# Kept-attention phase: private copy of the late tiles' softmax shifts, and its hand-over between the Vector and Scalar engines

A Trainium2 kernel in raw Bass, reviewed for correctness before it was run.

## The reference

~~~python
import numpy as np
import jax
import jax.numpy as jnp
def _softmax(x, axis=-1):
    return jax.nn.softmax(x, axis=axis)
def _gelu(x):
    return jax.nn.gelu(x, approximate=True)
def _silu(x):
    return jax.nn.silu(x)
def _sigmoid(x):
    return jax.nn.sigmoid(x)
def _layernorm(x, axis=-1, eps=1e-05):
    m = jnp.mean(x, axis=axis, keepdims=True)
    v = jnp.var(x, axis=axis, keepdims=True)
    return (x - m) / jnp.sqrt(v + eps)
def _scatter_add(tgt, idx, src, axis=0):
    return tgt.at[idx].add(src)
def _segment_sum(src, seg, n):
    return jax.ops.segment_sum(src, seg, n)
kernel_name = 'mk_lm_tower_d2_tok_ids4096_r4_b8214f'
def setup_inputs(seed: int=0):
    np.random.seed(seed)
    _w = jnp.asarray
    def _rec_inputs():
        import jax
        import jax.numpy as jnp
        _rk = jax.random.key(seed)
        x = jax.random.randint(jax.random.fold_in(_rk, 1), (2, 1024), 0, 12564, jnp.int32)
        return x
    x = _rec_inputs()
    def _L0_tok_setup():
        import jax, jax.numpy as jnp
        import numpy as np
        VOCAB = 50257
        C = 8
        B, T = (4, 1024)
        key = jax.random.key(seed)
        k1, k2, k3 = jax.random.split(key, 3)
        token_ids = jax.random.randint(k1, (B, T), 0, VOCAB)
        dim_embedding = jax.random.normal(k2, (VOCAB, C), dtype=jnp.float32)
        compatibility = jax.random.normal(k3, (C, C), dtype=jnp.float32) * 0.1
        return {'token_ids': token_ids, 'dim_embedding': dim_embedding, 'compatibility': compatibility}
    _L0_tok_all = _L0_tok_setup()
    _L0_tok_in = {k: v for k, v in _L0_tok_all.items() if k in ('dim_embedding', 'compatibility')}
    del _L0_tok_all
    def _L0_attn_setup():
        import jax, jax.numpy as jnp
        import numpy as np
        DIM = 1024
        NUM_HEAD = 32
        NUM_KV_HEAD = 8
        ROPE_THETA = 10000.0
        B, T = (2, 512)
        def apply_rope(x, start_pos=0, theta=ROPE_THETA):
            d = x.shape[-1]
            half = d // 2
            inv_freq = 1.0 / theta ** (jnp.arange(0, half, dtype=jnp.float32) / half)
            pos = jnp.arange(x.shape[1], dtype=jnp.float32) + start_pos
            ang = pos[:, None] * inv_freq[None, :]
            cos = jnp.cos(ang)[None, :, None, :]
            sin = jnp.sin(ang)[None, :, None, :]
            x1, x2 = (x[..., :half], x[..., half:])
            return jnp.concatenate([x1 * cos - x2 * sin, x1 * sin + x2 * cos], axis=-1)
        key = jax.random.key(seed)
        ks = jax.random.split(key, 5)
        scale = 0.02
        X = jax.random.normal(ks[0], (B, T, DIM), dtype=jnp.float32)
        Wq = jax.random.normal(ks[1], (DIM, DIM), dtype=jnp.float32) * scale
        Wk = jax.random.normal(ks[2], (DIM, DIM // NUM_HEAD * NUM_KV_HEAD), dtype=jnp.float32) * scale
        Wv = jax.random.normal(ks[3], (DIM, DIM // NUM_HEAD * NUM_KV_HEAD), dtype=jnp.float32) * scale
        Wo = jax.random.normal(ks[4], (DIM, DIM), dtype=jnp.float32) * scale
        return {'X': X, 'Wq': Wq, 'Wk': Wk, 'Wv': Wv, 'Wo': Wo}
    _L0_attn_all = _L0_attn_setup()
    _L0_attn_in = {k: v for k, v in _L0_attn_all.items() if k in ('Wq', 'Wk', 'Wv', 'Wo')}
    del _L0_attn_all
    def _L0_ffn_setup():
        import jax, jax.numpy as jnp
        import numpy as np
        R = 16
        NUM_EXPERTS = 8
        TOP_K = 2
        LORA_ALPHA = 32
        SCALING = LORA_ALPHA / R
        key = jax.random.key(seed)
        ks = jax.random.split(key, 6)
        d_in, d_out = (1024, 1024)
        x = jax.random.normal(ks[0], (4, 512, d_in), dtype=jnp.float32)
        W_base = jax.random.normal(ks[1], (d_out, d_in), dtype=jnp.float32) * 0.02
        b_base = jax.random.normal(ks[2], (d_out,), dtype=jnp.float32) * 0.02
        W_router = jax.random.normal(ks[3], (NUM_EXPERTS, d_in), dtype=jnp.float32) * 0.01
        A = jax.random.normal(ks[4], (NUM_EXPERTS, R, d_in), dtype=jnp.float32) * 0.02
        B = jax.random.normal(ks[5], (NUM_EXPERTS, d_out, R), dtype=jnp.float32) * 0.02
        return {'x': x, 'W_base': W_base, 'b_base': b_base, 'W_router': W_router, 'A': A, 'B': B}
    _L0_ffn_all = _L0_ffn_setup()
    _L0_ffn_in = {k: v for k, v in _L0_ffn_all.items() if k in ('W_base', 'b_base', 'W_router', 'A', 'B')}
    del _L0_ffn_all
    def _L1_attn_setup():
        import jax, jax.numpy as jnp
        import numpy as np
        H = 32
        HKV = 8
        D = 1024
        HD = D // H
        S = 256
        MASK_OUT = 0.9
        MIN_REMAIN = 128
        THETA = 10000.0
        def rope_tables(seq_len, hd):
            inv_freq = 1.0 / THETA ** (jnp.arange(0, hd, 2, dtype=jnp.float32) / hd)
            t = jnp.arange(seq_len, dtype=jnp.float32)
            freqs = jnp.outer(t, inv_freq)
            emb = jnp.concatenate([freqs, freqs], axis=-1)
            return (jnp.cos(emb), jnp.sin(emb))
        def rotate_half(x):
            x1, x2 = jnp.split(x, 2, axis=-1)
            return jnp.concatenate([-x2, x1], axis=-1)
        def apply_rope(x, cos, sin):
            return x * cos + rotate_half(x) * sin
        key = jax.random.key(seed)
        k0, k1, k2, k3, k4 = jax.random.split(key, 5)
        hidden_states = jax.random.normal(k0, (1, S, D), jnp.float32)
        Wq = jax.random.normal(k1, (D, D), jnp.float32) * 0.02
        Wk = jax.random.normal(k2, (HKV * HD, D), jnp.float32) * 0.02
        Wv = jax.random.normal(k3, (HKV * HD, D), jnp.float32) * 0.02
        Wo = jax.random.normal(k4, (D, D), jnp.float32) * 0.02
        return {'hidden_states': hidden_states, 'Wq': Wq, 'Wk': Wk, 'Wv': Wv, 'Wo': Wo}
    _L1_attn_all = _L1_attn_setup()
    _L1_attn_in = {k: v for k, v in _L1_attn_all.items() if k in ('Wq', 'Wk', 'Wv', 'Wo')}
    del _L1_attn_all
    def _L1_ffn_setup():
        import jax, jax.numpy as jnp
        import numpy as np
        ALPHA = 32
        R = 16
        SCALING = ALPHA / R
        key = jax.random.key(seed)
        k1, k2, k3, k4 = jax.random.split(key, 4)
        B_, S, D = (4, 512, 1024)
        H, r, O = (8, R, 1024)
        x = jax.random.normal(k1, (B_, S, D), dtype=jnp.float32)
        A = jax.random.normal(k2, (H, r, D), dtype=jnp.float32) * 0.02
        Bm = jax.random.normal(k3, (H, O, r), dtype=jnp.float32) * 0.02
        Wr = jax.random.normal(k4, (H, D), dtype=jnp.float32) * 0.02
        br = jnp.zeros((H,), dtype=jnp.float32)
        return {'x': x, 'A': A, 'B': Bm, 'Wr': Wr, 'br': br}
    _L1_ffn_all = _L1_ffn_setup()
    _L1_ffn_in = {k: v for k, v in _L1_ffn_all.items() if k in ('A', 'B', 'Wr', 'br')}
    del _L1_ffn_all
    return {'x': x, 'L0_tok_dim_embedding': _L0_tok_in['dim_embedding'], 'L0_tok_compatibility': _L0_tok_in['compatibility'], 'L0_attn_Wq': _L0_attn_in['Wq'], 'L0_attn_Wk': _L0_attn_in['Wk'], 'L0_attn_Wv': _L0_attn_in['Wv'], 'L0_attn_Wo': _L0_attn_in['Wo'], 'L0_ffn_W_base': _L0_ffn_in['W_base'], 'L0_ffn_b_base': _L0_ffn_in['b_base'], 'L0_ffn_W_router': _L0_ffn_in['W_router'], 'L0_ffn_A': _L0_ffn_in['A'], 'L0_ffn_B': _L0_ffn_in['B'], 'L1_attn_Wq': _L1_attn_in['Wq'], 'L1_attn_Wk': _L1_attn_in['Wk'], 'L1_attn_Wv': _L1_attn_in['Wv'], 'L1_attn_Wo': _L1_attn_in['Wo'], 'L1_ffn_A': _L1_ffn_in['A'], 'L1_ffn_B': _L1_ffn_in['B'], 'L1_ffn_Wr': _L1_ffn_in['Wr'], 'L1_ffn_br': _L1_ffn_in['br']}
def reference(x, L0_tok_dim_embedding, L0_tok_compatibility, L0_attn_Wq, L0_attn_Wk, L0_attn_Wv, L0_attn_Wo, L0_ffn_W_base, L0_ffn_b_base, L0_ffn_W_router, L0_ffn_A, L0_ffn_B, L1_attn_Wq, L1_attn_Wk, L1_attn_Wv, L1_attn_Wo, L1_ffn_A, L1_ffn_B, L1_ffn_Wr, L1_ffn_br):
    import jax
    import jax.numpy as jnp
    def _L0_tok_ref(token_ids, dim_embedding, compatibility):
        import jax, jax.numpy as jnp
        import numpy as np
        VOCAB = 50257
        C = 8
        B, T = (4, 1024)
        dim_probs = jax.nn.softmax(dim_embedding[token_ids], axis=-1)
        compat = jnp.einsum('btc,cd,bsd->bts', dim_probs, compatibility, dim_probs)
        mask_bias = jax.nn.sigmoid(compat) * 2 - 1
        return mask_bias
    def _L0_attn_ref(X, Wq, Wk, Wv, Wo):
        import jax, jax.numpy as jnp
        import numpy as np
        DIM = 1024
        NUM_HEAD = 32
        NUM_KV_HEAD = 8
        ROPE_THETA = 10000.0
        B, T = (2, 512)
        def apply_rope(x, start_pos=0, theta=ROPE_THETA):
            d = x.shape[-1]
            half = d // 2
            inv_freq = 1.0 / theta ** (jnp.arange(0, half, dtype=jnp.float32) / half)
            pos = jnp.arange(x.shape[1], dtype=jnp.float32) + start_pos
            ang = pos[:, None] * inv_freq[None, :]
            cos = jnp.cos(ang)[None, :, None, :]
            sin = jnp.sin(ang)[None, :, None, :]
            x1, x2 = (x[..., :half], x[..., half:])
            return jnp.concatenate([x1 * cos - x2 * sin, x1 * sin + x2 * cos], axis=-1)
        Bs, Ts, C = X.shape
        H, Hkv = (NUM_HEAD, NUM_KV_HEAD)
        dh = C // H
        G = H // Hkv
        Q = apply_rope((X @ Wq).reshape(Bs, Ts, H, dh))
        K = apply_rope((X @ Wk).reshape(Bs, Ts, Hkv, dh))
        V = (X @ Wv).reshape(Bs, Ts, Hkv, dh)
        Qh = Q.transpose(0, 2, 1, 3).reshape(Bs, Hkv, G, Ts, dh)
        Kh = K.transpose(0, 2, 1, 3)
        Vh = V.transpose(0, 2, 1, 3)
        scores = jnp.einsum('bkgtd,bksd->bkgts', Qh, Kh) / jnp.sqrt(jnp.float32(dh))
        causal = jnp.tril(jnp.ones((Ts, Ts), dtype=bool))
        scores = jnp.where(causal[None, None, None], scores, -jnp.inf)
        attn = jax.nn.softmax(scores, axis=-1)
        out = jnp.einsum('bkgts,bksd->bkgtd', attn, Vh)
        out = out.reshape(Bs, H, Ts, dh).transpose(0, 2, 1, 3).reshape(Bs, Ts, C)
        return out @ Wo
    def _L0_ffn_ref(x, W_base, b_base, W_router, A, B):
        import jax, jax.numpy as jnp
        import numpy as np
        R = 16
        NUM_EXPERTS = 8
        TOP_K = 2
        LORA_ALPHA = 32
        SCALING = LORA_ALPHA / R
        orig_shape = x.shape
        d_in = x.shape[-1]
        x_flat = x.reshape(-1, d_in)
        logits = x_flat @ W_router.T
        probs = jax.nn.softmax(logits, axis=-1)
        topk_probs, topk_idx = jax.lax.top_k(probs, TOP_K)
        topk_probs = topk_probs / jnp.sum(topk_probs, axis=-1, keepdims=True)
        onehot = jax.nn.one_hot(topk_idx, NUM_EXPERTS, dtype=x.dtype)
        combine = jnp.einsum('nk,nke->ne', topk_probs, onehot)
        h = jnp.einsum('nd,erd->ner', x_flat, A)
        hw = h * combine[:, :, None]
        expert_out = jnp.einsum('ner,eor->no', hw, B) * SCALING
        base_out = x_flat @ W_base.T + b_base
        out = base_out + expert_out
        return out.reshape(*orig_shape[:-1], W_base.shape[0])
    def _L1_attn_ref(hidden_states, Wq, Wk, Wv, Wo):
        import jax, jax.numpy as jnp
        import numpy as np
        H = 32
        HKV = 8
        D = 1024
        HD = D // H
        S = 256
        MASK_OUT = 0.9
        MIN_REMAIN = 128
        THETA = 10000.0
        def rope_tables(seq_len, hd):
            inv_freq = 1.0 / THETA ** (jnp.arange(0, hd, 2, dtype=jnp.float32) / hd)
            t = jnp.arange(seq_len, dtype=jnp.float32)
            freqs = jnp.outer(t, inv_freq)
            emb = jnp.concatenate([freqs, freqs], axis=-1)
            return (jnp.cos(emb), jnp.sin(emb))
        def rotate_half(x):
            x1, x2 = jnp.split(x, 2, axis=-1)
            return jnp.concatenate([-x2, x1], axis=-1)
        def apply_rope(x, cos, sin):
            return x * cos + rotate_half(x) * sin
        B, Sq, Dm = hidden_states.shape
        dtype = hidden_states.dtype
        neg = jnp.finfo(dtype).min
        q = (hidden_states @ Wq.T).reshape(B, Sq, H, HD).transpose(0, 2, 1, 3)
        k = (hidden_states @ Wk.T).reshape(B, Sq, HKV, HD).transpose(0, 2, 1, 3)
        v = (hidden_states @ Wv.T).reshape(B, Sq, HKV, HD).transpose(0, 2, 1, 3)
        rep = H // HKV
        k = jnp.repeat(k, rep, axis=1)
        v = jnp.repeat(v, rep, axis=1)
        cos, sin = rope_tables(Sq, HD)
        qr = apply_rope(q, cos, sin)
        kr = apply_rope(k, cos, sin)
        draft = jnp.einsum('bhqd,bhkd->bhqk', qr, kr)
        qi = jnp.arange(Sq)
        ki = jnp.arange(Sq)
        causal_future = qi[:, None] < ki[None, :]
        draft = draft + jnp.where(causal_future, neg, jnp.asarray(0.0, dtype))
        num_remain = max(min(Sq, MIN_REMAIN), Sq - int(Sq * MASK_OUT))
        _, draft_indices = jax.lax.top_k(draft, num_remain)
        mask = jnp.full((B, H, Sq, Sq), neg, dtype)
        b_idx = jnp.arange(B)[:, None, None, None]
        h_idx = jnp.arange(H)[None, :, None, None]
        s_idx = jnp.arange(Sq)[None, None, :, None]
        mask = mask.at[b_idx, h_idx, s_idx, draft_indices].set(0.0)
        mask = jnp.where(causal_future[None, None, :, :], neg, mask)
        scores = jnp.einsum('bhqd,bhkd->bhqk', qr, kr) / np.sqrt(HD).astype(np.float32) + mask
        attn = jax.nn.softmax(scores, axis=-1)
        out = jnp.einsum('bhqk,bhkd->bhqd', attn, v)
        out = out.transpose(0, 2, 1, 3).reshape(B, Sq, Dm)
        return out @ Wo.T
    def _L1_ffn_ref(x, A, B, Wr, br):
        import jax, jax.numpy as jnp
        import numpy as np
        ALPHA = 32
        R = 16
        SCALING = ALPHA / R
        H = A.shape[0]
        router_logits = jnp.einsum('bsd,hd->bsh', x, Wr) + br
        scores = H * jax.nn.softmax(router_logits, axis=-1)
        low = jnp.einsum('bsd,hrd->bshr', x, A)
        out = jnp.einsum('bshr,hor,bsh->bso', low, B, scores)
        return SCALING * out
    h = _L0_tok_ref(x, L0_tok_dim_embedding, L0_tok_compatibility)
    h = h + _L0_attn_ref(_layernorm(h, axis=-1), L0_attn_Wq, L0_attn_Wk, L0_attn_Wv, L0_attn_Wo)
    h = h + _L0_ffn_ref(_layernorm(h, axis=-1), L0_ffn_W_base, L0_ffn_b_base, L0_ffn_W_router, L0_ffn_A, L0_ffn_B)
    h = h + _L1_attn_ref(_layernorm(h, axis=-1), L1_attn_Wq, L1_attn_Wk, L1_attn_Wv, L1_attn_Wo)
    h = h + _L1_ffn_ref(_layernorm(h, axis=-1), L1_ffn_A, L1_ffn_B, L1_ffn_Wr, L1_ffn_br)
    return h
_drawn_inputs = setup_inputs
def setup_inputs(seed=0):
    import zlib
    import numpy as np
    out = dict(_drawn_inputs(seed))
    spreads = {'L1_ffn_br': (0.0, 0.278)}
    factors = {'L1_attn_Wq': 4.054, 'L1_attn_Wk': 4.584}
    for name, (base, spread) in spreads.items():
        noise = np.random.default_rng([zlib.crc32(name.encode()), seed]).standard_normal(out[name].shape)
        drawn = base * np.exp(spread * noise) if base else spread * noise
        out[name] = jnp.asarray(drawn.astype(out[name].dtype))
    for name, factor in factors.items():
        out[name] = (out[name] * factor).astype(out[name].dtype)
    return out
~~~

## The kernel before

This version failed with a data race:

~~~text
RaceCondition: Single-core race (core 0)
WRITE(a1_shift) without proper synchronization with prior op READ(a1_shift) which is Activation instruction #1392, but this WRITE is only synchronized with Activation instructions through #1374.
Prior Instruction I-12736 : ACT Activation wait:S[a1_masked]>=1 out=[dt.float32@a1_prob_set+4736:[[18432, 128], [1, 256]], dt.float32@a1_total_set+9:[[32, 128], [1, 1]]] in=[dt.float32@a1_prob_set+4736:[[18432, 128], [1, 256]], dt.float32@a1_shift_set+9:[[32, 128], [1, 1]], 1, 0] func=ActivationFunctionType.Exp  update:S[a1_late_done]++1
Current Instruction I-15223 : DVE TensorScalarPtr out=[dt.float32@a1_shift_set:[[32, 128], [1, 16]]] in=[dt.float32@a1_top_set:[[32, 128], [1, 16]], -1] op0=AluOpType.mult reverse0=False op1=AluOpType.bypass reverse1=False apply_transpose=False is_tensor_scalar_addr=False is_scalar_tensor_tensor=False is_tensor_tensor_scan=False negate_second_output=False 
~~~

Parts that the change does not touch are left out, as marked.

~~~python
from contextlib import ExitStack
from itertools import count
import concourse.bass as bass
from concourse import mybir
ALU = mybir.AluOpType
ACT = mybir.ActivationFunctionType
AX_X = mybir.AxisListType.X
F32 = mybir.dt.float32
BF16 = mybir.dt.bfloat16
I32 = mybir.dt.int32
U32 = mybir.dt.uint32
ds = bass.ds
P = 128
B = 2
T = 1024
D = 1024
NT = B * T // P
TT = T // P
KD = D // P
H = 32
HKV = 8
G = H // HKV
DH = D // H
HALF = DH // 2
QK = (H + HKV) * DH
QKV = QK + HKV * DH
NQK = QK // P
SPLITS = 3
Q_PARTS = ((0, 0, 0, 1), (1, 2, 1, 2))
K_PARTS = ((0, 1, 2, 0), (1, 0, 2, 1))
BANK = 512
C = 8
NE = 8
R = 16
ER = NE * R
SCALE = float(DH) ** -0.5
EPS = 1e-5
LORA = 2.0
KEEP = 128
AIM = KEEP - 3.5
MASKED = -1e18
TAKEN = -3e38
SEG = TT * (TT + 1) // 2 * P
NS = 2 * (TT - 1)
PASSES = 5
WIDE = 2.0 ** 116
STEEP = 2.0 ** 64
ALL_KEPT = -1e17
# ... lines 49 to 83 left out
def token_map(nc, ids, embedding, compat, const, h_dram):
    with ExitStack() as ctx:
        sb = lambda n, s, d=F32: ctx.enter_context(nc.sbuf_tensor(n, s, d))
        ps = lambda n, s: ctx.enter_context(nc.psum_tensor(n, s, F32))
        sem = lambda n: ctx.enter_context(nc.semaphore(n))
# ... lines 89 to 176 left out
NUMBERS = count()
# ... lines 178 to 185 left out
def project(nc, tag, w_in, use, w_dram, const, h_dram, qk_dram, v_dram):
    with ExitStack() as ctx:
        sb = lambda n, s, d=F32: ctx.enter_context(nc.sbuf_tensor(tag + n, s, d))
        ps = lambda n, s: ctx.enter_context(nc.psum_tensor(tag + n, s, F32))
        sem = lambda n: ctx.enter_context(nc.semaphore(tag + n))
# ... lines 191 to 205 left out
        ps_qk = ctx.enter_context(nc.psum_tensor(tag + "ps_qk", [P, 3, 2 * BANK], BF16))
# ... lines 207 to 212 left out
        TURNS = chunks(SPLITS * QK, 2 * BANK)
        NQ = len(TURNS)
# ... lines 215 to 434 left out
def attention(nc, const, qk_dram, v_dram, o_dram):
    GROUPS = B * HKV
    LOOPS = GROUPS // 2
    PAIRED = ((7, 0), (6, 1), (5, 2), (4, 3))
    UPG = len(PAIRED)
    UNITS = 2 * UPG
    SPU = 2 * G
    STEPS = UNITS * SPU
    WIDE = TT + 1
    SHARES = {i: [(0, i + 1)] if i < 4 else [(0, (i + 1) // 2), ((i + 1) // 2, i + 1 - (i + 1) // 2)] for i in range(TT)}
    CPU = sum(G * len(SHARES[i]) for i in PAIRED[0])
    CHUNKS = UNITS * CPU
    LOADED = 16 * 17
# ... lines 448 to 456 left out
    PLAN = plan()
    with ExitStack() as ctx:
        sb = lambda n, s, d=F32: ctx.enter_context(nc.sbuf_tensor("a0_" + n, s, d))
        ps = lambda n, s: ctx.enter_context(nc.psum_tensor("a0_" + n, s, F32))
        sem = lambda n: ctx.enter_context(nc.semaphore("a0_" + n))
# ... lines 462 to 466 left out
        probT = sb("probT", [P, 2, G, WIDE * P])
        shift = sb("shift", [P, 4])
        total, inv = sb("total", [P, 2, SPU]), sb("inv", [P, 2, SPU])
        inv_wide = sb("inv_wide", [P, 2, SPU * DH])
# ... lines 471 to 487 left out
        with nc.Block() as block:
# ... lines 489 to 579 left out
            def _(act):
                def body(at, first, last):
                    def exps(s):
# ... lines 583 to 590 left out
                        nc.scalar.activation(prob[:, s % 2, 0:w], ps_s[:, s % 2, 0:w], ACT.Exp,
                                             bias=shift[:, s % 4:s % 4 + 1],
                                             accum_out=total[:, u % 2, j:j + 1]).then_inc(exp_done, 1)
                    def evac(s):
# ... lines 595 to 617 left out
            def _(dve):
                dve.wait_ge(const_in, 32)
                nc.vector.tensor_copy(ident_b[:, :], ident[:, :])
                nc.vector.tensor_copy(bias_b[:, :], bias_f[:, :]).then_inc(const_ready, 1)
                def body(at, first, last):
                    def maxima(s):
                        u, i, m, mine = PLAN[s % STEPS]
                        dve.wait_ge(s_done, at(STEPS, s + 1))
                        c = s % 4
                        nc.vector.tensor_reduce(shift[:, c:c + 1], ps_s[:, s % 2, 0:(i + 1) * P], AX_X, ALU.max,
                                                negate=True).then_inc(shift_ready, 1)
                    def evac(s):
                        u, i, m, mine = PLAN[s]
                        for n, a, w in mine:
                            if n % 2 == 1:
                                dve.wait_ge(t_done, at(CHUNKS, n + 1))
                                wait_met(dve, pv_done, at(UNITS, u - 1))
                                c = (column(i, u) + a) * P
                                nc.vector.tensor_copy(probT[:, u % 2, m, c:c + w * P],
                                                      ps_t[:, n % 2, 0:w * P]).then_inc(probT_dve, 1)
                    def invert(u):
                        dve.wait_ge(exp_done, at(STEPS, (u + 1) * SPU))
                        nc.vector.reciprocal(inv[:, u % 2, :], total[:, u % 2, :]).then_inc(inv_ready, 1)
                    def normalise(u):
                        x = u % UNITS // UPG
                        high, low = PAIRED[u % UPG]
                        dve.wait_ge(invT_ready, at(UNITS, u + 1))
                        nc.vector.tensor_tensor(
                            o[:, x, :].rearrange("p (i c) -> p i c", c=P)[:, low:high + 1:high - low, :],
                            ps_o[:, u % 2, 0:2 * P].rearrange("p (i c) -> p i c", c=P),
                            invT[:, u % 2, :].rearrange("p (i c) -> p i c", c=P), ALU.mult).then_inc(o_ready, 1)
                    if first:
                        maxima(0)
                    for s in range(STEPS):
                        if s + 1 < STEPS or not last:
                            maxima(s + 1)
                        evac(s)
                        if s % SPU == 0 and not (first and s < SPU):
                            invert(s // SPU - 1)
                        if s % SPU == 3 and not (first and s < SPU):
                            normalise(s // SPU - 1)
                    if last:
                        invert(UNITS - 1)
                        normalise(UNITS - 1)
                over_pairs(dve, body)
def kept_attention(nc, const, qk_dram, v_dram, o_dram):
    PAIRS = B * H // 2
    PPG = G // 2
    TILES = [(m, i) for m in range(2) for i in range(TT)]
    RANKED = [(m, i) for m, i in TILES if i]
    CH = [(n, m, i, a, w) for n, (m, i, a, w) in enumerate(
        (m, i, a, w) for m, i in TILES for a, w in chunks((i + 1) * P))]
    NC = len(CH)
    EARLY = [n for n, (m, i) in enumerate(TILES) if m == 0 or i == 0]
    LATE = [n for n, (m, i) in enumerate(TILES) if m == 1 and i]
    NE0, NL = len(EARLY), len(LATE)
    with ExitStack() as ctx:
        sb = lambda n, s, d=F32: ctx.enter_context(nc.sbuf_tensor("a1_" + n, s, d))
        ps = lambda n, s: ctx.enter_context(nc.psum_tensor("a1_" + n, s, F32))
        sem = lambda n: ctx.enter_context(nc.semaphore("a1_" + n))
        ident, bias_f = sb("ident", [P, P]), sb("bias_f", [P, P])
        ident_b, bias_b = sb("ident_b", [P, P], BF16), sb("bias_b", [P, P], BF16)
        table = sb("table", [P, 5, NS])
        iota = sb("iota", [P, 8])
        q, k, v = sb("q", [P, 2, G, T], BF16), sb("k", [P, 2, T], BF16), sb("v", [P, TT * DH])
        x = sb("x", [P, 2, 2 * SEG])
        prob = sb("prob", [P, 2, 2 * SEG])
        probT = sb("probT", [P, 2, T])
        o = sb("o", [P, TT, G * DH])
        sign, last = sb("sign", [P, SEG], FP8), sb("last", [P, 2 * SEG], FP8)
        below = sb("below", [P, 2, T])
        top, shift = sb("top", [P, 2, 2 * TT]), sb("shift", [P, 2, 2 * TT])
        total, inv = sb("total", [P, 2, 2 * TT]), sb("inv", [P, 2 * TT])
        stats, mv = sb("stats", [P, NS, 6]), sb("mv", [P, NS, 2])
        var, var_h, tmp, rs, dev = (sb(n, [P, NS]) for n in ("var", "var_h", "tmp", "rs", "dev"))
        state = sb("state", [P, 2, 4, NS])
        bracket = sb("bracket", [P, 2, 2, 2, NS])
        side = sb("side", [P, 2, NS], I32)
        span, new, open_ = sb("span", [P, 2, NS]), sb("new", [P, NS]), sb("open", [P, NS], I32)
        miss, miss2 = sb("miss", [P, NS]), sb("miss2", [P, NS])
        over, off_aim, steep = sb("over", [P, NS]), sb("off_aim", [P, NS]), sb("steep", [P, NS])
        rank, nine = sb("rank", [P, NS]), sb("nine", [P, NS, 9])
        hot, pick = sb("hot", [P, NS, 8]), sb("pick", [P, NS, 8])
        limit, follow = sb("limit", [P, NS]), sb("follow", [P, NS])
        fail, failT = sb("fail", [P, 32]), sb("failT", [P, 32])
        fail2, fail2T, flag, any_flag = sb("fail2", [P, 32]), sb("fail2T", [P, 32]), sb("flag", [P, 32], I32), sb("any", [P, 1], I32)
        quadrants = sb("quadrants", [1, 4], I32)
        best, floor = sb("best", [P, 8]), sb("floor", [P, 1])
        ps_s, ps_t, ps_o = ps("ps_s", [P, 2, 2 * BANK]), ps("ps_t", [P, 3, BANK]), ps("ps_o", [P, 2 * TT, DH])
        const_in, const_ready = sem("const_in"), sem("const_ready")
        qk_in, v_in, o_out = sem("qk_in"), sem("v_in"), sem("o_out")
        s_done, x_ready = sem("s_done"), sem("x_ready")
        t_ready, signs_done = sem("t_ready"), sem("signs_done")
        exp_done, prob_ready = sem("exp_done"), sem("prob_ready")
        limit_ready, masked, late_done = sem("limit_ready"), sem("masked"), sem("late_done")
        turn_done, probT_ready, pv_done, o_ready = sem("turn_done"), sem("probT_ready"), sem("pv_done"), sem("o_ready")
        def ps_seg(m, i):
            return m * SEG + off(i)
        def stages(s):
            return dict(score=s + 1 < PAIRS, search=0 <= s < PAIRS, keep=0 <= s - 1 < PAIRS, value=0 <= s - 2 < PAIRS)
        ALL = dict(score=True, search=True, keep=True, value=True)
        FIRST_LOOP, LOOPS = 4, (PAIRS - 6) // 2
        def over_slots(eng, slot):
            for s in range(-1, FIRST_LOOP):
                slot(s, s % 2, stages(s))
            with eng.Fori(0, LOOPS) as r:
                for c in (0, 1):
                    slot(r * 2 + (FIRST_LOOP + c), c, ALL)
            for s in range(FIRST_LOOP + 2 * LOOPS, PAIRS + 2):
                slot(s, s % 2, stages(s))
        def share(seq, part, parts):
            return seq[len(seq) * part // parts:len(seq) * (part + 1) // parts]
        with nc.Block() as block:
            @block.sync
            def _(sp):
                sp.dma_start(ident[:, :], const["ident"]).then_inc(const_in, 16)
                sp.dma_start(bias_f[:, :], const["causal"]).then_inc(const_in, 16)
                sp.dma_start(table[:, :, :], const["search"].rearrange("p (a n) -> p a n", a=5)).then_inc(const_in, 16)
                sp.dma_start(iota[:, :], const["iota"][:, 0:8]).then_inc(const_in, 16)
                load_queries_keys(sp, 0, q[:, :, :, :], k[:, :, :], qk_dram, qk_in)
                load_values(sp, 0, v[:, :], v_dram, v_in)
                def load_next(g):
                    load_queries_keys(sp, g + 1, q[:, :, :, :], k[:, :, :], qk_dram, qk_in,
                                      lambda: wait_alone(sp, s_done, g * (4 * TT) + 4 * TT, const_in, 64))
                def group(g, ahead, more):
                    if ahead:
                        load_next(g + 1)
                    store_outputs(sp, g, o[:, :, :], o_dram, o_out,
                                  lambda: wait_alone(sp, o_ready, g * PPG + PPG, const_in, 64))
                    wait_alone(sp, o_out, g * 16 + 16, const_in, 64)
                    if more:
                        load_values(sp, g + 1, v[:, :], v_dram, v_in)
                load_next(0)
                with sp.Fori(0, B * HKV - 2) as g:
                    group(g, True, True)
                group(B * HKV - 2, False, True)
                group(B * HKV - 1, False, False)
            @block.tensor
            def _(pe):
                pe.wait_ge(const_ready, 1)
                def slot(s, par, st):
                    def scores(n):
# ... lines 760 to 785 left out
                                                  v[:, b * DH:(b + 1) * DH], start=(b == 0), stop=(b == i))
                        mm.then_inc(pv_done, 1)
                    if st["value"]:
                        if par == 0:
                            pe.wait_ge(v_in, (s - 2) * 8 + 16)
                        pe.wait_ge(prob_ready, (s - 2) * (TT - 1) + (TT - 1))
                        if not (isinstance(s, int) and s == 2):
                            pe.wait_ge(o_ready, s - 2)
                        for n in range(2 * TT):
                            if n == LATE[0]:
                                pe.wait_ge(late_done, (s - 2) * NL + NL)
                            for c in CH:
                                if c[1:3] == TILES[n]:
                                    turn(*c)
                            if n:
                                values(n - 1)
                        values(2 * TT - 1)
                    if st["score"]:
                        for n in range(2 * TT):
                            scores(n)
                over_slots(pe, slot)
            @block.scalar
            def _(act):
                def slot(s, par, st):
                    def evac(n, m, i, a, w):
                        tile = TILES.index((m, i))
                        act.wait_ge(turn_done, (s - 2) * NC + (n + 1))
                        nc.scalar.copy(probT[:, tile % 2, a:a + w], ps_t[:, n % 3, 0:w]).then_inc(probT_ready, 1)
                    EVAC_PASSES = 2
                    counted = [sum(2 + i for _, i in (RANKED * EVAC_PASSES)[:k]) + 20 * (k // NS)
                               for k in range(EVAC_PASSES * NS + 1)]
                    moved = [sum(c[4] for c in CH[:k]) for k in range(NC)]
                    after = [sum(f * moved[-1] < g * counted[-1] for f in counted[1:]) for g in moved]
                    def evacs(step):
                        if st["value"]:
                            for k, c in enumerate(CH):
                                if min(after[k], EVAC_PASSES * NS - 1) == step:
                                    evac(*c)
                    def count(p):
                        if p == 0:
                            act.drain()
                        wait_alone(act, t_ready, s * PASSES + (p + 1), const_in, 64)
                        for n, (m, i) in enumerate(RANKED):
                            at, w = ps_seg(m, i), (i + 1) * P
                            if n == TT - 1:
                                act.drain()
                            to = last[:, at:at + w] if p == PASSES - 1 else sign[:, off(i):off(i) + w]
                            ins = nc.scalar.activation(to, x[:, par, at:at + w], ACT.Sign, scale=-1.0, saturate=False,
                                                       bias=state[:, par, 0, n:n + 1], accum_out=state[:, par, 2, n:n + 1])
                            if n < NS - 1:
                                evacs(p * NS + n)
                        ins.then_inc(signs_done, 1)
                        evacs(p * NS + NS - 1)
                    def exps(n, y):
                        m, i = TILES[n]
                        at, w = ps_seg(m, i), (i + 1) * P
                        if i:
                            ins = nc.scalar.activation(prob[:, y, at:at + w], x[:, y, at:at + w], ACT.Exp,
                                                       bias=shift[:, y, n:n + 1])
                        else:
                            ins = nc.scalar.activation(prob[:, y, at:at + w], x[:, y, at:at + w], ACT.Exp,
                                                       bias=shift[:, y, n:n + 1], accum_out=total[:, y, n:n + 1])
                        ins.then_inc(exp_done, 1)
                    def late_exps():
                        for k, n in enumerate(LATE):
                            m, i = TILES[n]
                            at, w = ps_seg(m, i), (i + 1) * P
                            act.wait_ge(masked, (s - 1) * NL + (k + 1))
                            nc.scalar.activation(prob[:, 1 - par, at:at + w], prob[:, 1 - par, at:at + w], ACT.Exp,
                                                 bias=shift[:, 1 - par, n:n + 1],
                                                 accum_out=total[:, 1 - par, n:n + 1]).then_inc(late_done, 1)
                    EXPS = {2: EARLY[:6], 3: EARLY[6:]}
                    for p in range(PASSES):
                        if st["search"]:
                            count(p)
                        else:
                            for n in range(NS):
                                evacs(p * NS + n)
                        if st["search"] and p in EXPS:
                            if p == 2 and not (isinstance(s, int) and s < 2):
                                act.wait_ge(o_ready, s - 1)
                            for n in EXPS[p]:
                                exps(n, par)
                    if st["keep"]:
                        late_exps()
                over_slots(act, slot)
            @block.gpsimd
            def _(pool):
                def slot(s, par, st):
                    y = 1 - par
                    def mask(n):
                        m, i = TILES[n]
                        r = RANKED.index((m, i))
                        at, w = ps_seg(m, i), (i + 1) * P
                        gap = prob[:, y, at:at + w]
                        nc.gpsimd.tensor_scalar(gap, x[:, y, at:at + w], STEEP, steep[:, r:r + 1], ALU.mult, ALU.add)
                        pool.drain()
                        nc.gpsimd.tensor_scalar(gap, gap, 0.0, TAKEN, ALU.min, ALU.max)
                        pool.drain()
                        nc.gpsimd.tensor_tensor(gap, gap, x[:, y, at:at + w], ALU.add).then_inc(masked, 1)
                    if st["keep"]:
                        wait_alone(pool, limit_ready, s, const_in, 64)
                        for n in LATE:
                            mask(n)
                over_slots(pool, slot)
            @block.vector
            def _(dve):
                dve.wait_ge(const_in, 64)
                nc.vector.tensor_copy(ident_b[:, :], ident[:, :])
                nc.vector.tensor_copy(bias_b[:, :], bias_f[:, :]).then_inc(const_ready, 1)
                nc.vector.memset(fail[:, :], 0.0)
                nc.vector.memset(fail2[:, :], 0.0)
                nc.vector.memset(floor[:, :], MASKED)
                dve.drain()
                quantile, per_sign, aim, sign_low, sign_high = (table[:, k_, :] for k_ in range(5))
                for z in range(2):
                    for c in (1, 3):
                        nc.vector.tensor_copy(state[:, z, c, :], aim)
                def slot(s, par, st):
                    y = 1 - par
                    t, signs = state[:, par, 0, :], state[:, par, 2, :]
                    def start(z):
                        t0 = state[:, z, 0, :]
                        dve.drain()
                        for n, (m, i) in enumerate(RANKED):
                            at = ps_seg(m, i)
                            step = 1 if i == 1 else 2 if i < 4 else 4
                            nc.vector.bn_stats(stats[:, n, :], x[:, z, at:at + i * P:step])
                        nc.vector.tensor_scalar(shift[:, z, :], top[:, z, :], -1.0, None, ALU.mult)
                        dve.drain()
                        for n in range(NS):
                            nc.vector.bn_aggr(mv[:, n, :], stats[:, n, :])
                        dve.drain()
                        nc.vector.tensor_scalar(var[:, :], mv[:, :, 1], 1e-20, None, ALU.add)
                        nc.vector.tensor_scalar(var_h[:, :], mv[:, :, 1], 1e-20, -0.5, ALU.add, ALU.mult)
                        dve.drain()
                        inv_sqrt(nc, dve, var[:, :], var_h[:, :], tmp[:, :], rs[:, :], 1)
                        nc.vector.tensor_tensor(dev[:, :], var[:, :], rs[:, :], ALU.mult)
                        dve.drain()
# ... lines 925 to 1036 left out
                        with dve.Fori(0, KEEP // 8):
                            nc.vector.max(best[:, :], left)
                            dve.drain()
                            nc.vector.match_replace(out=left, in_to_replace=best[:, :], in_values=left,
                                                    imm_value=TAKEN)
                            dve.drain()
                        nc.vector.tensor_scalar(lost, left, TAKEN / 2, None, ALU.is_gt)
                        nc.vector.memset(limit[:, n:n + 1], ALL_KEPT)
                        dve.drain()
                        nc.vector.copy_predicated(x[:, y, at:at + w], lost, floor[:, :].to_broadcast([P, w]))
                        dve.drain()
                    def keep(n):
                        m, i = TILES[n]
                        if n not in EARLY or i == 0:
                            return
                        r = RANKED.index((m, i))
                        at, w = ps_seg(m, i), (i + 1) * P
                        if n == 1:
                            dve.wait_ge(exp_done, (s - 1) * NE0 + NE0)
                        nc.vector.scalar_tensor_tensor(out=prob[:, y, at:at + w], in0=x[:, y, at:at + w],
                                                       scalar=limit[:, r:r + 1], in1=prob[:, y, at:at + w],
                                                       op0=ALU.is_ge, op1=ALU.mult,
                                                       accum_out=total[:, y, n:n + 1]).then_inc(prob_ready, 1)
                    def fetch(n):
                        m, i = TILES[n]
                        at, w = ps_seg(m, i), (i + 1) * P
                        dve.wait_ge(s_done, (s + 1) * (2 * TT) + (n + 1))
                        if n in LATE and st["keep"]:
                            dve.wait_ge(masked, (s - 1) * NL + (LATE.index(n) + 1))
                        nc.vector.tensor_scalar(x[:, y, at:at + w], ps_s[:, n % 2, 0:w], 1.0, None, ALU.mult, ALU.max,
                                                accum_out=top[:, y, n:n + 1]).then_inc(x_ready, 1)
                    def keep_and_fetch(tiles):
                        for first in tiles[::2]:
                            if st["keep"]:
                                for n in (first, first + 1):
                                    keep(n)
                                dve.drain()
                            if st["score"]:
                                for n in (first, first + 1):
                                    fetch(n)
                    def normalise():
                        dve.wait_ge(pv_done, (s - 2) * (2 * TT) + 2 * TT)
                        nc.vector.reciprocal(inv[:, :], total[:, par, :])
                        dve.drain()
                        for m in range(2):
                            c = (2 * par + m) * DH
                            ins = nc.vector.tensor_tensor(
                                o[:, :, c:c + DH], ps_o[:, m * TT:(m + 1) * TT, :],
                                inv[:, m * TT:(m + 1) * TT].unsqueeze(2).to_broadcast([P, TT, DH]), ALU.mult)
                        ins.then_inc(o_ready, 1)
                    def exact_where_needed():
                        with dve.If_ne(raised(any_flag), 0):
                            wait_alone(dve, exp_done, (s - 1) * NE0 + NE0, const_in, 64)
                            for n in range(NS):
                                with dve.If_ne(raised(flag[:, n:n + 1]), 0):
                                    select_exactly(n)
                                dve.nop()
                        dve.nop()
                        dve.drain()
                    RANKS = [range(0, TT - 1), range(TT - 1, NS), (), (), ()]
                    KEEPS = [(), (), range(0, 2), range(2, 10), range(10, 2 * TT)]
                    def part(p):
                        if st["keep"]:
                            if p == 0:
                                wait_alone(dve, signs_done, s * PASSES, const_in, 64)
                            rank_some(RANKS[p])
                            if p == 2:
                                choose()
                                exact_where_needed()
                                nc.vector.tensor_scalar(steep[:, :], limit[:, :], -STEEP, None,
                                                        ALU.mult).then_inc(limit_ready, 1)
                        if p == 2 and st["value"]:
                            normalise()
                        keep_and_fetch(KEEPS[p])
                        if p == 4 and st["score"]:
                            start(y)
                    for p in range(PASSES):
                        part(p)
                        if st["search"] and p < PASSES - 1:
                            narrow(p)
                            dve.drain()
                any_raised = dve.alloc_register("any_raised")
                over_slots(dve, slot)
def mixture(nc, tag, w_in, use, wo_dram, ar_dram, b_dram, base_dram, bias_dram, const, h_dram, o_dram, out_dram, turned):
    top2 = base_dram is not None
    AR = ER + NE
    with ExitStack() as ctx:
        sb = lambda n, s, d=F32: ctx.enter_context(nc.sbuf_tensor(tag + n, s, d))
        ps = lambda n, s: ctx.enter_context(nc.psum_tensor(tag + n, s, F32))
        sem = lambda n: ctx.enter_context(nc.semaphore(tag + n))
        ident = sb("ident", [P, P])
        iota = sb("iota", [P, NE])
        wo = sb("wo", [P, KD, D])
        base = sb("base", [P, KD, D]) if top2 else None
        ar = sb("ar", [P, KD, AR])
        bT = sb("bT", [P, D])
        bias = sb("bias", [P, D if top2 else NE])
        o, h, y = sb("o", [P, 2, D]), sb("h", [P, 2, D]), sb("y", [P, 2, D])
        o_rows = o_dram.rearrange("(k p) c -> p k c", p=P) if turned else None
        hn = sb("hn", [P, D])
        oT, hT = sb("oT", [P, D]), sb("hT", [P, D])
        low, lowT = sb("low", [P, ER]), sb("lowT", [P, P])
        stats, mv, rstd = sb("stats", [P, 12]), sb("mv", [P, 2]), sb("rstd", [P, 4])
        logit, mix, one = sb("logit", [P, NE]), sb("mix", [P, NE]), sb("one", [P, NE])
        top, neg, total, inv = sb("top", [P, 1]), sb("neg", [P, 1]), sb("total", [P, 1]), sb("inv", [P, 1])
        weight = sb("weight", [P, NE])
        expd, best, at, at_f = sb("expd", [P, NE]), sb("best", [P, 8]), sb("at", [P, 8], U32), sb("at_f", [P, 2])
        part = sb("part", [P, 2])
        ps_wo, ps_y, ps_t = ps("ps_wo", [P, D]), ps("ps_y", [P, D]), ps("ps_t", [P, D])
        ps_a, ps_l = ps("ps_a", [P, BANK]), ps("ps_l", [P, BANK])
        const_in, rest_in = sem("const_in"), sem("rest_in")
        base_in = sem("base_in")
        o_in, h_in, y_out = [sem("o_in0"), sem("o_in1")], [sem("h_in0"), sem("h_in1")], [sem("y_out0"), sem("y_out1")]
        oT_done, oT_ready, wo_done, added = sem("oT_done"), sem("oT_ready"), sem("wo_done"), sem("added")
        hn_ready, hT_done, hT_ready, a_done = sem("hn_ready"), sem("hT_done"), sem("hT_ready"), sem("a_done")
        neg_ready, exp_done, low_ready = sem("neg_ready"), sem("exp_done"), sem("low_ready")
        lowT_done, lowT_ready, y_done, y_ready = sem("lowT_done"), sem("lowT_ready"), sem("y_done"), sem("y_ready")
        ab_loads = 4
        with nc.Block() as block:
            @block.sync
            def _(sp):
                def load_o(at, par):
                    if turned:
                        sp.dma_start(o[:, par, :].rearrange("p (k c) -> p k c", c=P),
                                     o_rows[:, :, ds(at, P)]).then_inc(o_in[par], 16)
                    else:
                        sp.dma_start(o[:, par, :], o_dram[ds(at, P), :]).then_inc(o_in[par], 16)
                for j in range(2):
                    load_o(j * P, j)
                    sp.dma_start(h[:, j, :], h_dram[j * P:(j + 1) * P, :]).then_inc(h_in[j], 16)
                sp.dma_start(ident[:, :], const["ident"]).then_inc(const_in, 16)
                for k in range(KD):
                    sp.dma_start(wo[:, k, :], wo_dram[k * P:(k + 1) * P, :]).then_inc(w_in[k], 16)
                sp.dma_start(iota[:, :], const["iota"][:, 0:NE]).then_inc(rest_in, 16)
                sp.dma_start(bias[:, :], bias_dram.partition_broadcast(P)).then_inc(rest_in, 16)
                sp.dma_start(ar[:, :, :], ar_dram.rearrange("(k p) n -> p k n", p=P)).then_inc(rest_in, 16)
                sp.dma_start(bT[:, :], b_dram).then_inc(rest_in, 16)
                if top2:
                    sp.dma_start(base[:, :, :], base_dram.rearrange("(k p) n -> p k n", p=P)).then_inc(base_in, 16)
# ... lines 1176 to 1278 left out
            def _(act):
# ... lines 1280 to 1295 left out
                def step(j, par, first, last):
# ... lines 1297 to 1300 left out
                    act.wait_ge(neg_ready, j + 1)
                    nc.scalar.activation(expd[:, :], logit[:, :], ACT.Exp, bias=neg[:, :],
                                         accum_out=total[:, :]).then_inc(exp_done, 1)
                    if not last:
# ... lines 1305 to 1311 left out
            def _(dve):
# ... lines 1313 to 1325 left out
                def route(j, par):
# ... lines 1327 to 1329 left out
                    else:
                        nc.vector.tensor_tensor(logit[:, :], ps_a[:, ER:AR], bias[:, 0:NE], ALU.add)
                    dve.drain()
                    nc.vector.tensor_reduce(top[:, :], logit[:, :], AX_X, ALU.max)
# ... lines 1334 to 1366 left out
                def finish(j, par):
                    if not (isinstance(j, int) and j < 2):
                        dve.wait_ge(y_out[par], (j - par) * 8)
                    if top2:
                        nc.vector.tensor_tensor(h[:, par, :], h[:, par, :], bias[:, :], ALU.add)
                        dve.drain()
                    dve.wait_ge(y_done, j + 1)
# ... lines 1374 to 1384 left out
def constants():
# ... lines 1386 to 1395 left out
    tile = np.tile(np.arange(1, TT), 2)[None, :]
# ... lines 1397 to 1410 left out
def build(nc, t, out, const):
    dram = lambda n, s, d=F32: nc.dram_tensor(n, s, d, kind="Internal").ap()
# ... lines 1413 to 1415 left out
    with ExitStack() as ctx:
        w_in = [ctx.enter_context(nc.semaphore(f"w_in{k}")) for k in range(KD)]
# ... lines 1418 to 1424 left out
def kernel(**inputs):
# ... lines 1426 to 1448 left out
    for group, aps in ((arrays, taps), (consts, tabs)):
        for name, a in group.items():
            a = np.ascontiguousarray(a)
            feed[f"in_{name}"] = a
            aps[name] = nc.dram_tensor(f"in_{name}", a.shape, mybir.dt.from_np(a.dtype), kind="ExternalInput").ap()
    out = nc.dram_tensor("out_0", (B, T, D), F32, kind="ExternalOutput").ap()
# ... lines 1455 to 1458 left out
~~~

## The change

The late exponentials of one pair of heads run at the end of a Scalar-engine slot, while the Vector engine is already writing the next same-parity pair's maxima into `shift`. The change gives the late tiles their own small buffer, `late_shift`. The Vector engine fills it from `shift` once the kept set has been chosen, just before it signals `limit_ready`. The late exponentials take their bias from that copy, so `start` may overwrite `shift` without waiting for them.

~~~diff
--- before.py
+++ after.py
@@ -686,8 +686,9 @@
         o = sb("o", [P, TT, G * DH])
         sign, last = sb("sign", [P, SEG], FP8), sb("last", [P, 2 * SEG], FP8)
         below = sb("below", [P, 2, T])
         top, shift = sb("top", [P, 2, 2 * TT]), sb("shift", [P, 2, 2 * TT])
+        late_shift = sb("late_shift", [P, NL])
         total, inv = sb("total", [P, 2, 2 * TT]), sb("inv", [P, 2 * TT])
         stats, mv = sb("stats", [P, NS, 6]), sb("mv", [P, NS, 2])
         var, var_h, tmp, rs, dev = (sb(n, [P, NS]) for n in ("var", "var_h", "tmp", "rs", "dev"))
         state = sb("state", [P, 2, 4, NS])
@@ -851,9 +852,9 @@
                             m, i = TILES[n]
                             at, w = ps_seg(m, i), (i + 1) * P
                             act.wait_ge(masked, (s - 1) * NL + (k + 1))
                             nc.scalar.activation(prob[:, 1 - par, at:at + w], prob[:, 1 - par, at:at + w], ACT.Exp,
-                                                 bias=shift[:, 1 - par, n:n + 1],
+                                                 bias=late_shift[:, k:k + 1],
                                                  accum_out=total[:, 1 - par, n:n + 1]).then_inc(late_done, 1)
                     EXPS = {2: EARLY[:6], 3: EARLY[6:]}
                     for p in range(PASSES):
                         if st["search"]:
@@ -1102,8 +1103,9 @@
                             rank_some(RANKS[p])
                             if p == 2:
                                 choose()
                                 exact_where_needed()
+                                nc.vector.tensor_copy(late_shift[:, :], shift[:, y, LATE[0]:LATE[-1] + 1])
                                 nc.vector.tensor_scalar(steep[:, :], limit[:, :], -STEEP, None,
                                                         ALU.mult).then_inc(limit_ready, 1)
                         if p == 2 and st["value"]:
                             normalise()
~~~

## The check

The check is the build for the chip, then a run in the instruction-level simulator with its race detector on. The run must end, and the outputs must be finite and agree with the reference within bounds. The ways it can end:

A. it passes
B. a data race: two accesses to the same memory (SBUF, PSUM or DRAM) that nothing orders, a PSUM bank conflict among them
C. a semaphore race: a wait that different increments can meet, or an increment or clear that is not ordered with a wait and can change what the wait sees
D. deadlock or hang: instructions wait on each other for ever, whether the build finds the cycle, the simulator stops, or the run times out
E. NaN or inf turns up in an output or on the way
F. wrong values: finite, but they differ from the reference by more than the check allows
G. a read of memory that was never written or still holds another tile's data, or an access out of bounds
H. the build refuses the kernel: no space, an operand or instruction that the hardware rules do not allow, or a check of the builder such as low-precision accumulation
I. the chip stops the program with an error

## The review, before the run

**Shapes and indices, safe.** TT = 8, so `LATE` is tiles 9..15 and NL = 7. `shift[:, y, LATE[0]:LATE[-1] + 1]` is 7 columns, and column k belongs to tile 9 + k, as `late_shift[:, k:k + 1]` expects.

**Right pair, safe.** At p == 2 of slot s, `shift[:, y]` still holds pair s-1. `start(y)` replaces it only at p == 4.

**Copy to late exponentials (RAW), safe.** The copy precedes the `steep` instruction that carries `.then_inc(limit_ready, 1)`. Pool waits on `limit_ready`, then increments `masked`, and ACT waits `masked >= (s - 1) * NL + (k + 1)`. An uncounted earlier instruction covered by a later increment is already the pattern for `ident_b` and `const_ready`.

**The reported race on `shift`, closed.** Only early exponentials read `shift` on ACT now. They run in passes 2 and 3 of the slot before the one that overwrites that parity.

**SBUF, safe.** The phase adds up to about 210,100 bytes per partition. The Trainium skill's "SBUF — State Buffer" leaves about 208 KiB (212,992 bytes) usable. The new tile adds 28 bytes.

**PSUM, unchanged.** `ps_s` takes 4 banks, `ps_t` 3 and `ps_o` 1.

**Numerics.** Scaling by 2^64 is exact, so x equal to the limit gives 0. A masked x of about -1e18 scales to about -1.8e37, which is finite. The late path has never run to an output comparison, so some value risk stays.

**Reuse of `late_shift` (WAR), the doubtful place.** The buffer has one copy with no parity, and it is rewritten every slot with `keep`. Before the write in slot s, DVE must know that ACT's late exponentials of slot s-1 have finished. DVE never waits on `late_done` in the code shown; only PE does.

- In slots with `search`, `narrow(0)` and `narrow(1)` come before p == 2. The earlier report fits `narrow` waiting on the current slot's sign passes: 1392 - 1374 = 18 is three early exponentials, 14 signs, then the first late one. Those sign passes follow the previous slot's `late_exps()` on ACT, so slots 2..31 are ordered.
- PAIRS = 32. `over_slots` ends with slots 30 to 33. In slot 32, `keep` is true (31 < 32) but `search` is false, so `if st["search"] and p < PASSES - 1: narrow(p)` does not run.
- DVE's only unconditional visible wait before the copy in slot 32 is `wait_alone(dve, signs_done, s * PASSES, ...)`, with value 160. The last sign of slot 31's pass 4 meets it. ACT issues slot 31's seven late exponentials after that sign, so the wait does not cover them.
- `normalise()` would give the order: `pv_done` comes from PE, which waited `late_done >= 30 * 7 + 7`. It stands after the copy, at `if p == 2 and st["value"]`.
- The conditional `exp_done` wait in `exact_where_needed` covers ACT only through slot 31's last early exponential, which ACT issues before that slot's late ones.
- Slot 31 adds nothing later: `score` is false, so neither `fetch` nor `start` runs, and pass 4 has no `narrow`.

So in slot 32 the write of `late_shift` has no ordering path from slot 31's ACT reads. Ranking probably takes longer than the seven exponentials, so the values may come out right. The detector judges ordering and not elapsed time, as "only synchronized with Activation instructions through #1374" shows.

**Sibling hazard.** `steep` has the same hole in slot 32. Pool's reads in slot 31 are normally covered by the `masked` wait in `fetch`, which slot 31 skips. The write to `steep` comes right after the copy.

**Other late buffers, safe.** `prob` late regions are rewritten two slots later, after `normalise` has seen `pv_done`. Late columns of `total` are read after `pv_done`, hence after `late_done`. `x` late regions are guarded by the `masked` wait in `fetch`.

**Least trust:** the `late_shift` copy in the drain slot s = PAIRS. A `late_done` or `pv_done` wait inside the elided `rank_some` or `choose` would save it.

Chances: A 10, B 81, C 2, D 1, E 1, F 3, G 1, H 1, I 0.

Forecast: B.

## The result

The version failed with a data race.

~~~text
RaceCondition: Single-core race (core 0)
WRITE(a1_late_shift) without proper synchronization with prior op READ(a1_late_shift) which is Activation instruction #4692, but this WRITE is only synchronized with Activation instructions through #4691.
Prior Instruction I-13847 : ACT Activation wait:S[a1_masked]>=211 out=[dt.float32@a1_prob_set+4736:[[18432, 128], [1, 256]], dt.float32@a1_total_set+9:[[32, 128], [1, 1]]] in=[dt.float32@a1_prob_set+4736:[[18432, 128], [1, 256]], dt.float32@a1_late_shift_set:[[7, 128], [1, 1]], 1, 0] func=ActivationFunctionType.Exp  update:S[a1_late_done]++1
Current Instruction I-20205 : DVE TensorCopy out=[dt.float32@a1_late_shift_set:[[7, 128], [1, 7]]] in=[dt.float32@a1_shift_set+25:[[32, 128], [1, 7]]] 
~~~

## The repair

A later version passed the same check. Against the failing version:

~~~diff
--- before.py
+++ after.py
@@ -1098,18 +1098,20 @@
                     KEEPS = [(), (), range(0, 2), range(2, 10), range(10, 2 * TT)]
                     def part(p):
                         if st["keep"]:
                             if p == 0:
                                 wait_alone(dve, signs_done, s * PASSES, const_in, 64)
                             rank_some(RANKS[p])
                             if p == 2:
                                 choose()
                                 exact_where_needed()
+                                if not (isinstance(s, int) and s == 1):
+                                    dve.wait_ge(late_done, (s - 1) * NL)
                                 nc.vector.tensor_copy(late_shift[:, :], shift[:, y, LATE[0]:LATE[-1] + 1])
                                 nc.vector.tensor_scalar(steep[:, :], limit[:, :], -STEEP, None,
                                                         ALU.mult).then_inc(limit_ready, 1)
                         if p == 2 and st["value"]:
                             normalise()
                         keep_and_fetch(KEEPS[p])
                         if p == 4 and st["score"]:
                             start(y)
                     for p in range(PASSES):
~~~

## Why

**The fault.** `late_shift` is one buffer of 7 columns with no parity, `late_shift = sb("late_shift", [P, NL])`. DVE rewrites it in every slot with `keep`, slots 1 to 32. ACT reads it at the end of the same slots in `late_exps()`. Nothing in the change makes DVE wait for the previous slot's reads before the next `tensor_copy`.

**Placing the two accesses.** The prior instruction waits on `a1_masked` >= 211. The code waits for `(s - 1) * NL + (k + 1)` with NL = 7, and 211 = 30 * 7 + 1, so s = 31 and k = 0. Its `total` column is offset 9, which is tile 9 of parity 0, as slot 31 requires.

The current instruction reads `a1_shift_set+25`. 25 = 16 + 9 means y = 1, hence an even slot. The next slot with `keep` after 31 is 32, the last one, where `search` is false.

**Why nothing orders them.** In slot 32 DVE first runs `wait_alone(dve, signs_done, s * PASSES, const_in, 64)`, with value 160. Slots 0 to 31 give 5 increments each, so the last sign of pass 4 in slot 31 meets it. No evacuation runs after that sign, because evacuations are clamped to the first two passes. No early exponential follows it either, since `EXPS` covers passes 2 and 3. The next ACT instruction is the first late exponential. This is the message: synchronised through #4691, conflicting read #4692.

In earlier slots `narrow` runs before the copy. The previous failure's "through #1374" fits `narrow(3)` waiting on the current slot's signs, which follow the previous slot's late exponentials on ACT. In slot 32 `if st["search"] and p < PASSES - 1` is false. `normalise()`, which would order the two through `pv_done` and `late_done`, comes after the copy.

**What the change did achieve.** The earlier report was on `a1_shift` in slot 1 (`a1_masked` >= 1). This run reached slot 32 without a report on that buffer.

**The repair.** The line that cures it is `dve.wait_ge(late_done, (s - 1) * NL)`, placed before the copy. Slots 1 to s-1 produce exactly (s - 1) * 7 increments; for s = 32 that is 217, reached only when slot 31's seventh late exponential has completed. It is a real ordering, since each increment sits on the reading instruction itself. The guard for s == 1 only skips a wait for zero. In slots where `narrow` already orders the two, the wait should add nothing to correctness.

No cycle arises. Slot s-1's late exponentials depend on `limit_ready` of slot s-1, which DVE has already given. The later version passed.

The wait also covers `steep`, written right after the copy. `late_done` at 217 implies `masked` at 217, and so Pool's reads of `steep` in slot 31 are over.

**Not settled.** The run reports one race, so it does not show whether the write to `steep` would have been reported next. The bodies of `narrow`, `rank_some` and `choose` are left out. The report shows only that no wait in them gave the needed order in slot 32.

## On a chip

The missing order is real on a chip: the engines run independently and only semaphores order them, as the Trainium skill's "Trainium Architecture — The Big Picture" states. Whether harm follows depends on timing that nothing shown measures. By the code, a late exponential with the wrong shift scales `prob` and its `accum_out` total alike and `normalise` divides that factor out, so, if each instruction uses one shift per row throughout, damage would need overflow or underflow.

## The review in hindsight

The review forecast B and named the buffer, the slot and both accesses. The deciding step was to leave the steady loop and ask what still runs in the drain: "In slot 32, `keep` is true (31 < 32) but `search` is false", so the ordering that `narrow` gave by accident is gone. It then matched the value 160 to the last sign of slot 31, which the tool's #4691 and #4692 bear out.

It decoded the earlier report correctly: 18 instructions are three early exponentials, 14 signs and the first late one. That showed how far DVE was synchronised in a slot with `search`.

One gap is small. It said the values "may come out right" on timing alone, and did not see that a wrong shift cancels between `prob` and `total` unless the range is exceeded.

## What to carry to other kernels

When a private copy replaces a shared buffer, check the copy's own reuse: who reads the last contents, and which wait stands before the next write. Where a pipelined loop is ordered only by a wait in another stage, repeat the check in the fill and drain trips, where that stage may be switched off. Of the producer's own instructions, its semaphore covers at most those up to its increment; readers issued after it need a wait on a later increment.
